# A change to a kernel

A Trainium2 kernel in raw Bass. Each change is traced through the code before it is run; then its result is given, and at the end why.

## The inputs

The reference program's inputs, by name, type and shape:

~~~text
L0_attn_hidden_states: float32 [8, 512, 128]
L0_attn_norm_w: float32 [128]
L0_attn_in_proj_w: float32 [128, 5152]
L0_attn_conv_w: float32 [3072, 4]
L0_attn_conv_b: float32 [3072]
L0_attn_dt_bias: float32 [32]
L0_attn_A_log: float32 [32]
L0_attn_D: float32 [32]
L0_attn_gate_norm_w: float32 [2048]
L0_attn_out_proj_w: float32 [2048, 128]
L0_ffn_ln1_g: float32 [128]
L0_ffn_ln1_b: float32 [128]
L0_ffn_w1: float32 [512, 128]
L0_ffn_b1: float32 [512]
L0_ffn_ln2_g: float32 [512]
L0_ffn_ln2_b: float32 [512]
L0_ffn_w2: float32 [128, 512]
L0_ffn_b2: float32 [128]
~~~

## The kernel

This version passes the check below. Parts that the changes do not touch are left out, as marked.

~~~python
from contextlib import ExitStack
import numpy as np
import concourse.bass as bass
from concourse import mybir
F32 = mybir.dt.float32
F32R = mybir.dt.float32r
BF16 = mybir.dt.bfloat16
ALU = mybir.AluOpType
ACT = mybir.ActivationFunctionType
AX_X = mybir.AxisListType.X
P = 128
NB, S, DM = 8, 512, 128
H, HP, G, NS, KW = 32, 64, 8, 64, 4
DI = H * HP
CH = S // P
NCH = NB * CH
UNITS, R = G // 2, 4
SLOTS = UNITS * R
TILES = 10
CONVS = 6
HID = 512
HT = HID // P
EPS = 1e-5
MAGIC = 1.5 * 2.0 ** 23
Z0, X0, B0, C0, DT0 = 0, DI, 2 * DI, 2 * DI + G * NS, 2 * DI + 2 * G * NS
DPROJ = DT0 + H
PLAN = [[2], [3, 4], [0, 1], [5]]
CONV_ORDER = [(q, t) for q in range(UNITS) for r in range(R) for t in PLAN[r]]
NCONV = len(CONV_ORDER)
def tap_numbers():
    found, n = {}, 0
    for q in range(UNITS):
        for r in range(R):
            for shift in range(1, KW):
                for t in PLAN[r]:
                    found[q, t, shift] = n
                    n += 1
    return found
TAP = tap_numbers()
NTAP = len(TAP)
LAG_SSD, LAG_M, LAG_STATE, LAG_Y, LAG_SUM, LAG_VAR, LAG_FACTOR, LAG_NORM, LAG_OUT = 4, 5, 6, 7, 8, 12, 13, 14, 15
NXW = 2 * (CH - 1)
SUM_SLOTS, QUANT_SLOTS, QUANT_END = (5, 6), (6, 7), 12
EARLY_STEPS = {12: -2, 13: -1, 14: 0}
XN_SLOT = 7
XO_SLOT = LAG_OUT
def back(b, n, lag):
    m = n - lag
    while m < 0:
        b, m = b - 1, m + SLOTS
    if isinstance(b, int) and not 0 <= b < NB:
        return None
    return b, m
def following(b):
    return None if isinstance(b, int) and b + 1 >= NB else b + 1
def misc_plan():
    plan = []
    for q in range(UNITS):
        for r in range(R):
            n = 4 * q + r
            plan.append((n, "xt", LAG_SSD, 0))
            plan.append((n, "s", LAG_STATE, 0))
            if r == 0:
                plan.append((n, "var", LAG_VAR, 0))
                plan += [(n, "cb", LAG_SSD, 0), (n, "cb", LAG_SSD, 1)]
            if r == 1:
                plan.append((n, "bt", LAG_M, 0))
# ... lines 68 to 73 left out
MISC = misc_plan()
DT_STEPS = 16
ROOT_STEPS = (2, 10)
EARLY_ROWS = {1: (1, 2), 2: (3, 4), 3: (5, 6, 7)}
PROJ = [(4 * q + r, t) for q in range(UNITS) for r in range(R) for t in PLAN[r] + ["z"]]
assert len(PROJ) % 2 == 0
FIRST_BANKS = (0, 4, 1, 5, 6, 7)
assert len(MISC) % 2 == 0
def log1p_series(degree=9):
    fit = np.polynomial.chebyshev.Chebyshev.interpolate(lambda x: np.log1p(0.5 + 0.5 * x) / (0.5 + 0.5 * x), degree)
    return [float(c) * 2.0 ** k for k, c in enumerate(np.polynomial.chebyshev.cheb2poly(fit.coef))]
def build(nc, hid_in, norm_w, in_w, conv_w, conv_b, dt_bias, a_log, d_skip, gnorm_w, out_w,
          ln1_g, ln1_b, w1, b1, ln2_g, ln2_b, w2, b2, out):
    ctx = ExitStack()
    with ctx:
        def sb(name, shape, dt=F32):
            return ctx.enter_context(nc.sbuf_tensor(name, shape, dt))
        def pb(name, shape, dt=F32):
            return ctx.enter_context(nc.psum_tensor(name, shape, dt))
        def sem(name):
            return ctx.enter_context(nc.semaphore(name))
# ... lines 95 to 116 left out
        dt_all = sb("dt_all", [P, NCH, H])
        spread = sb("spread", [P, R, 3, S])
        da_dram = nc.dram_tensor("decay_scratch", (H, NB * S), F32, kind="Internal").ap()
        pr_dram = nc.dram_tensor("product_scratch", (H, NB * S), F32, kind="Internal").ap()
        xn_dram = nc.dram_tensor("xn_scratch", (P, NCH, DM), F32, kind="Internal").ap()
        res_dram = nc.dram_tensor("residual_scratch", (P, NCH, DM), F32, kind="Internal").ap()
        x1_dram = nc.dram_tensor("x1_scratch", (P, NCH, DM), F32, kind="Internal").ap()
# ... lines 124 to 134 left out
        cdec = sb("cdec", [P, 4, S])
        pend = sb("pend", [P, 4, CH])
        xw = sb("xw", [P, 2, CH - 1, P])
        hpk = sb("hpk", [P, 2, CH - 1, NS])
# ... lines 139 to 146 left out
        def xn_of(ring, b):
            return ring[:, bass.ds(b % 2, 1), :].rearrange("p a s -> p (a s)")
        def chan_of(q, t):
            return 0 if t == 0 else 1 + (CONVS - 1) * (q % 2) + t - 1
        bank = [pb(f"bank{i}", [P, S]) for i in range(8)]
        proj_bank, ident_bank, misc_bank, y_bank, out_bank = bank[0:2], bank[3], bank[4:6], (bank[6], bank[2]), bank[7]
        def tile_bank(b, n, t):
            if isinstance(b, int) and b == 0 and n < R and t != "z":
                return bank[FIRST_BANKS[CONV_ORDER.index((0, t))]]
            return proj_bank[PROJ.index((n, t)) % 2]
# ... lines 157 to 205 left out
        rows_stored = [sem("rows_stored_even"), sem("rows_stored_odd")]
        spread_loaded = [sem(f"spread_loaded_{i}") for i in range(R)]
        wo_scaled = sem("wo_scaled")
        proj_ready = sem("proj_ready")
# ... lines 210 to 229 left out
        scanned = sem("scanned")
        cdec_done = sem("cdec_done")
        pend_done = sem("pend_done")
        m_done = sem("m_done")
        s_ready = sem("s_ready")
        hstep = sem("hstep")
        y_ready = sem("y_ready")
        skipped = sem("skipped")
        gated_done = sem("gated_done")
# ... lines 239 to 283 left out
        def after(eng, s, per, b, i):
            if isinstance(b, int) and b * per + i + 1 <= 0:
                return
            eng.wait_ge(s, b * per + (i + 1))
        def xdt_there(eng, b, m):
            after(eng, xdt_done, 2 * CH * SLOTS, b, 2 * CH * (m + 1) - 1)
        def raw_t(i):
            return work[:, 1024 * i:1024 * i + 1024].rearrange("p (c d) -> p c d", d=DM)
# ... lines 292 to 311 left out
        def ffn_steps(step, loop):
            step(1, 1, 0)
            with loop(1, NB // 2 - 1) as k:
                step(k * 2, 0, k)
                step(k * 2 + 1, 1, k)
            for i in range(NB - 2, NB + 2):
                step(i, i % 2, i // 2)
        def early(step, b, n):
            if b == NB and n in EARLY_STEPS:
                i = EARLY_STEPS[n]
                step(i, i % 2, i // 2)
        def there(i, shift):
            return not isinstance(i, int) or 0 <= i + shift < NB
        def reach(eng, s, value, per, more=0):
            if isinstance(value, int) and value * per + more <= 0:
                return
            eng.wait_ge(s, value * per + more)
        def tile_sources(q):
            found = []
            bsrc = raw_w2[:, P * q:P * q + P]
            csrc = raw_w2[:, G * NS + P * q:G * NS + P * q + P]
            found.append((0, (bsrc, lambda w: w[:, q, 0, :])))
            found.append((1, (csrc, lambda w: w[:, q, 1, :])))
            for t0, at in ((2, X0), (CONVS, Z0)):
                src = raw_w[:, at + 512 * q:at + 512 * q + 512].rearrange("p (a r d) -> p r a d", a=2, r=R)
                found.append((t0, (src, lambda w, t0=t0: w[:, q, t0:t0 + R, :].rearrange("p r (a d) -> p r a d", a=2))))
            return found
        NSMALL = 2 + 2 * UNITS * 4 + 4 + 4
        def misc_position(kind, n, k=0):
            return [j for j, x in enumerate(MISC) if x[0] == n and x[1] == kind][k]
        def misc_of(kind, n, k=0):
            return misc_bank[misc_position(kind, n, k) % 2][:, :]
        block = ctx.enter_context(nc.Block())
        @block.sync
        def _(sp):
            x_v = hid_in.rearrange("b (c p) d -> p (b c) d", p=P)
            for i in range(4):
                sp.dma_start(xg[i], x_v[:, 8 * i:8 * i + 8, :]).then_inc(x_loaded[i], 16)
            with nc.allow_non_contiguous_dma(reason="small parameters"):
                sp.dma_start(nw[:, :], norm_w.rearrange("(p o) -> p o", o=1)).then_inc(w2_loaded, 16)
            sp.dma_start(raw_w2, in_w[:, 4096:DPROJ]).then_inc(w2_loaded, 16)
            sp.dma_start(raw_w, in_w[:, 0:4096]).then_inc(w_loaded, 16)
            with nc.allow_non_contiguous_dma(reason="small parameters"):
                sp.dma_start(dtb[:, :], dt_bias.rearrange("(o h) -> o h", o=1).broadcast_to([P, H])).then_inc(small_loaded, 16)
                sp.dma_start(alog[:, :], a_log.rearrange("(o h) -> o h", o=1).broadcast_to([P, H])).then_inc(small_loaded, 16)
                for a in range(2):
                    half = slice(HP * a, HP * a + HP)
                    for q in range(UNITS):
                        sp.dma_start(cw[half, q, 2:CONVS, :],
                                     conv_w[0:DI].rearrange("(q a r p) k -> q a p r k", q=UNITS, a=2, r=R)[q, a]).then_inc(small_loaded, 16)
                        sp.dma_start(cb_bias[half, q, 2:CONVS],
                                     conv_b[0:DI].rearrange("(q a r p) -> q a p r", q=UNITS, a=2, r=R)[q, a]).then_inc(small_loaded, 16)
                        sp.dma_start(gnw[half, R * q:R * q + R],
                                     gnorm_w.rearrange("(q a r p) -> q a p r", q=UNITS, a=2, r=R)[q, a]).then_inc(small_loaded, 16)
                        sp.dma_start(dskip[half, R * q:R * q + R],
                                     d_skip.rearrange("(q a r) -> q a r", q=UNITS, a=2)[q, a:a + 1].broadcast_to([HP, R])).then_inc(small_loaded, 16)
                for t, at in ((0, DI), (1, DI + G * NS)):
                    sp.dma_start(cw[:, :, t, :], conv_w[at:at + G * NS].rearrange("(q p) k -> p q k", p=P)).then_inc(small_loaded, 16)
                    sp.dma_start(cb_bias[:, :, t], conv_b[at:at + G * NS].rearrange("(q p) -> p q", p=P)).then_inc(small_loaded, 16)
                sp.dma_start(fg1[:, :], ln1_g.rearrange("(p o) -> p o", o=1)).then_inc(small_loaded, 16)
                sp.dma_start(fb1[:, :], ln1_b.rearrange("(p o) -> p o", o=1)).then_inc(small_loaded, 16)
                sp.dma_start(fg2[:, :], ln2_g.rearrange("(t p) -> p t", p=P)).then_inc(small_loaded, 16)
                sp.dma_start(fb2[:, :], ln2_b.rearrange("(t p) -> p t", p=P)).then_inc(small_loaded, 16)
            for a in range(2):
                src = out_w.rearrange("(q a r p) d -> a p q r d", q=UNITS, a=2, r=R)[a]
                for q in range(UNITS):
                    sp.dma_start(w_out[HP * a:HP * a + HP, R * q:R * q + R, :], src[:, q]).then_inc(wo_loaded, 16)
            for i in range(4):
                sp.wait_ge(xn_done, i + 1)
                sp.dma_start(xn_dram[:, 8 * i:8 * i + 8, :], raw_t(i)).then_inc(xn_stored, 16)
            for i in range(4):
                sp.wait_ge(resid, i + 1)
                sp.dma_start(res_dram[:, 8 * i:8 * i + 8, :], xg[i]).then_inc(res_stored, 16)
            sp.wait_ge(res_stored, 64)
            sp.wait_ge(xn_stored, 64)
            def store_rows(i):
                sp.wait_ge(rows_ready, i + 1)
                sp.dma_start(da_dram[:, S * i:S * i + S], da_stage[i % 2]).then_inc(rows_stored[i % 2], 16)
                sp.dma_start(pr_dram[:, S * i:S * i + S], pr_stage[i % 2]).then_inc(rows_stored[i % 2], 16)
            def spread_rows(b, m):
                q, r = divmod(m, R)
                tok = bass.ds(b * S, S)
                after(sp, cdec_done, SLOTS, b, m - R)
                after(sp, pend_done, SLOTS, b, m - R)
                head = 8 * q + r
                sp.dma_start(spread[:, r, 0:2, :], da_dram[head:head + 5:4, tok].unsqueeze(0).broadcast_to([P, 2, S])).then_inc(spread_loaded[r], 16)
                for a in range(2):
                    sp.dma_start(spread[HP * a:HP * a + HP, r, 2, :],
                                 pr_dram[head + 4 * a:head + 4 * a + 1, tok].broadcast_to([HP, S])).then_inc(spread_loaded[r], 16)
            def residual_turn(b):
                if not (isinstance(b, int) and b < 2):
                    sp.wait_ge(x1_done, b - 1)
                    sp.dma_start(x1_dram[:, bass.ds((b - 2) * CH, CH), :], r_stage[:, :, :]).then_inc(x1_stored, 16)
                    sp.wait_ge(x1_stored, (b - 1) * 16)
                sp.dma_start(r_stage[:, :, :], res_dram[:, bass.ds((b - 1) * CH, CH), :]).then_inc(res_loaded, 16)
            def slot(b, n):
                if n == 0 and following(b) is not None:
                    sp.wait_ge(xnt_ready, b + 1)
                    sp.dma_start(xn_stage[:, :, :], xn_dram[:, bass.ds((b + 1) * CH, CH), :]).then_inc(staged, 16)
                if n == 2 and not (isinstance(b, int) and b == 0):
                    residual_turn(b)
                spread_rows(b, n)
            store_rows(0)
            sp.wait_ge(rows_stored[0], 32)
            for n in range(R):
                slot(0, n)
            for i in range(1, NB):
                store_rows(i)
            for k in range(2):
                sp.wait_ge(rows_stored[k], 32 * NB // 2)
            for n in range(R, SLOTS):
                slot(0, n)
            for n in range(SLOTS):
                slot(1, n)
            with sp.Fori(2, NB - 1) as b:
                for n in range(SLOTS):
                    slot(b, n)
            for n in range(SLOTS):
                slot(NB - 1, n)
            residual_turn(NB)
            sp.wait_ge(silu_done, NB * NCONV)
            sp.dma_start(qw[:, 0, :].rearrange("p (t d) -> p t d", d=DM), w1.rearrange("(t p) d -> p t d", p=P)).then_inc(q_load, 16)
            sp.dma_start(qw[:, 1, :], w2).then_inc(q_load, 16)
            def load(i, par):
                reach(sp, f_xn, i, CH, CH)
                sp.dma_start(fx[:, par, :, :], x1_dram[:, bass.ds((i + 2) * CH, CH), :]).then_inc(f_loaded[par], 16)
            def step(i, par, k):
                if there(i, 2) and not (isinstance(i, int) and i <= 1):
                    load(i, par)
            sp.wait_ge(m_done, NB * SLOTS)
            sp.wait_ge(y_ready, NB * SLOTS)
            for i in range(-2, 0):
                load(i, i % 2)
            sp.dma_start(bias1[:, :], b1.rearrange("(o h) -> o h", o=1).broadcast_to([P, HID])).then_inc(b1_load, 16)
            sp.dma_start(bias2[:, :], b2.rearrange("(o h) -> o h", o=1).broadcast_to([P, DM])).then_inc(b_load, 16)
            for i in range(0, 2):
                load(i, i % 2)
            sp.wait_ge(x1_done, NB)
            sp.dma_start(x1_dram[:, (NB - 1) * CH:NB * CH, :], r_stage[:, :, :]).then_inc(x1_stored, 16)
            sp.wait_ge(x1_stored, 16 * NB)
            sp.dma_start(fres, x1_dram).then_inc(b_load, 16)
            ffn_steps(step, sp.Fori)
            sp.wait_ge(f_stored, 16 * NB)
        @block.gpsimd
        def _(gp):
            gp.memset(ident4[:, :], 0.0).then_inc(consts, 1)
            gp.memset(neghalf[:, :], -0.5).then_inc(consts, 1)
            gp.memset(eps_c[:, :], EPS).then_inc(consts, 1)
            gp.memset(zeros, 0.0).then_inc(consts, 1)
            gp.memset(blockones[:, :], 0.0).then_inc(consts, 1)
            gp.wait_ge(consts, 5)
# ... lines 463 to 478 left out
            def slot(b, n):
# ... lines 480 to 487 left out
                if back(b, n, LAG_NORM) is not None:
# ... lines 489 to 492 left out
                    gp.tensor_tensor(gated[:, v % 2, m % R, :], gated[:, v % 2, m % R, :], rbs[:, :], ALU.mult).then_inc(normed, 1)
                if back(b, n, LAG_SSD) is not None:
                    bb, m = back(b, n, LAG_SSD)
                    if m % R == 0:
                        after(gp, silu_done, NCONV, bb, CONV_ORDER.index((m // R, 1)))
                    after(gp, spread_loaded[m % R], 48 * UNITS, bb, 48 * (m // R) + 47)
                    after(gp, y_ready, SLOTS, bb, m - R)
                    gp.tensor_tensor(cdec[:, m % R, :], spread[:, m % R, 2, :], chan[:, chan_of(m // R, 1), :], ALU.mult).then_inc(cdec_done, 1)
                ssd = back(b, n, LAG_M)
                if ssd is not None:
                    bb, m = ssd
                    mq, mr = divmod(m, R)
                    after(gp, cb_copied, 2 * UNITS, bb, 2 * mq + 1)
# ... lines 506 to 518 left out
            def step(i, par, k):
# ... lines 520 to 529 left out
                    reach(gp, f_nrm, i, CH, -CH)
                    gp.tensor_tensor(r_h, ve_h, neghalf[:, 0:CH], ALU.pow).then_inc(f_hr, 1)
                if there(i, -1):
                    if isinstance(i, int) and i == 1:
                        gp.wait_ge(b_load, 32)
                    rest = fres[:, bass.ds((i - 1) * CH, CH), :]
                    gp.tensor_tensor(rest, rest, bias2[:, :].unsqueeze(1).broadcast_to([P, CH, DM]), ALU.add).then_inc(f_xb, 1)
            for n in range(SLOTS):
                slot(0, n)
            with gp.Fori(1, NB - 1) as b:
                for n in range(SLOTS):
                    slot(b, n)
            for b in (NB - 1, NB):
                for n in range(SLOTS):
                    slot(b, n)
                    early(step, b, n)
            gp.wait_ge(xo_ready, NB)
            ffn_steps(step, gp.Fori)
        @block.scalar
        def _(act):
            for i in range(4):
                act.wait_ge(cent, i + 1)
                act.activation(raw_t(i), xc[i], ACT.Square).then_inc(sqd, 1)
            for k in range(2):
                act.wait_ge(rstep_v, ROOT_STEPS[k])
                act.activation(root, var_eps, ACT.Sqrt).then_inc(rstep_a, 1)
            for b in range(NB):
                if b == 1:
                    act.wait_ge(w2_loaded, 32)
                    act.activation(raw_w2, raw_w2, ACT.Copy, scale=nw[:, :]).then_inc(w_norm, 1)
                act.wait_ge(xn_t, b + 1)
                if b >= 2:
                    act.wait_ge(dt_mm, b - 1)
                act.activation(xn_cm[b % 2][:, :], bank[b % 2][:, :], ACT.Copy).then_inc(xn_copied, 1)
            act.wait_ge(xnt_ready, 1)
            act.activation(xn_hi[:, 0, :], bank[6][:, :], ACT.Copy).then_inc(hi_done, 1)
            act.wait_ge(dt_raw, 2)
            act.activation(wk[1], wk[0], ACT.Abs).then_inc(raw_parts, 1)
            act.wait_ge(raw_parts, 1)
            act.activation(wk[1], wk[1], ACT.Exp, scale=-1.0).then_inc(dtstep_a, 1)
            act.wait_ge(dt_aux, 2)
            act.activation(aexp[:, :, :], aexp[:, :, :], ACT.Exp).then_inc(dtstep_a, 1)
            act.wait_ge(w_loaded, 16)
            act.activation(raw_w, raw_w, ACT.Copy, scale=nw[:, :]).then_inc(w_norm, 1)
            act.wait_ge(w_norm, 2)
            for q in range(UNITS):
                for t0, src in tile_sources(q):
                    act.activation(src[1](w_hi), src[0], ACT.Copy).then_inc(whi, 1)
            act.wait_ge(wo_loaded, 16 * 2 * UNITS)
            act.wait_ge(small_loaded, NSMALL * 16)
            for k in range(SLOTS):
                act.activation(w_out[:, k, :], w_out[:, k, :], ACT.Copy, scale=gnw[:, k:k + 1]).then_inc(wo_scaled, 1)
            act.wait_ge(dtstep_v, DT_STEPS)
            act.activation(wk[4], wk[4], ACT.Exp, scale=-1.0).then_inc(dtstep_a, 1)
            act.wait_ge(dtstep_a, 3)
            act.wait_ge(xn_stored, 64)
            def rows(i):
                act.wait_ge(da_t, i + 1)
                if i >= 2:
                    act.wait_ge(rows_stored[i % 2], 32 * (i // 2))
                act.activation(da_stage[i % 2], bank[2][0:H, :], ACT.Copy).then_inc(da_copied, 1)
            rows(0)
            act.wait_ge(res_stored, 64)
            def slot(b, n):
                q, r = divmod(n, R)
                real = not (isinstance(b, int) and b == NB)
                weigh = back(b, n, LAG_M)
                if weigh is not None:
                    bb, m = weigh
                    mr = m % R
                    after(act, scanned, 2 * SLOTS, bb, 2 * m + 1)
                    xdt_there(act, bb, m)
                    after(act, s_ready, SLOTS, bb, m - 2)
                    for c in range(CH - 1):
                        for a in range(2):
                            half = slice(HP * a, HP * a + HP)
                            act.activation(xw[:, mr % 2, c, half], xdt[:, mr, P * c + HP * a:P * c + HP * a + HP], ACT.Copy,
                                           scale=lm[:, mr, a, P * c + P - 1:P * c + P]).then_inc(xw_done, 1)
                if real:
                    for t in PLAN[r]:
                        ci = CONV_ORDER.index((q, t))
                        after(act, proj_ready, NCONV, b, ci)
                        after(act, silu_done, NCONV, b, ci - 4)
                        act.activation(conv[:, ci % 4, :], tile_bank(b, n, t)[:, :], ACT.Identity,
                                       scale=cw[:, q, t, KW - 1:KW], bias=cb_bias[:, q, t:t + 1]).then_inc(acc_init, 1)
                prev = back(b, n, 1)
                if prev is not None:
                    bb, m = prev
                    pq, prr = divmod(m, R)
                    for t in PLAN[prr]:
                        i = CONV_ORDER.index((pq, t))
                        after(act, tap, NTAP, bb, TAP[pq, t, KW - 1])
                        if t == 0:
                            after(act, bt_ready, UNITS, bb, pq - 1)
                            after(act, cb_ready, 2 * UNITS, bb, 2 * (pq - 1) + 1)
                        elif t == 1:
                            after(act, cdec_done, SLOTS, bb, 4 * (pq - 2) + 3)
                        else:
                            after(act, skipped, SLOTS, bb, 4 * (pq - 2) + t - 2)
                        act.activation(chan[:, chan_of(pq, t), :], conv[:, i % 4, :], ACT.Silu).then_inc(silu_done, 1)
                ssd = back(b, n, LAG_SSD)
                if isinstance(b, int) and (b, n) == (0, LAG_SUM):
                    for k in range(2):
                        act.wait_ge(rows_stored[k], 32 * NB // 2)
                if ssd is not None:
                    bb, m = ssd
                    after(act, xt_ready, SLOTS, bb, m)
                    after(act, y_ready, SLOTS, bb, m - 4)
                    for c in range(CH):
                        for a in range(2):
                            at = P * c + HP * a
                            head = 8 * (m // R) + 4 * a + r
                            dt_h = dt_all[:, bass.ds(bb * CH + c, 1), head:head + 1].rearrange("p c h -> p (c h)")
                            act.activation(xdt[:, r, at:at + HP], misc_of("xt", n)[:, at:at + HP], ACT.Copy, scale=dt_h).then_inc(xdt_done, 1)
                yy = back(b, n, LAG_SUM)
                if yy is not None:
                    bb, m = yy
                    after(act, gated_done, SLOTS, bb, m)
                    v = m // R
                    if m % R == 0:
                        after(act, var_ready, UNITS, bb, v - 2)
                        after(act, ssum_step, 3 * UNITS, bb, 3 * v - 1)
                        dst = ssum[:, v % 2, :]
                    else:
                        after(act, ssum_step, 3 * UNITS, bb, 3 * v + m % R - 2)
                        dst = sq[:, :]
                    act.activation(dst, gated[:, v % 2, m % R, :], ACT.Square).then_inc(sq_done, 1)
                if r == 1 and back(b, n, LAG_FACTOR) is not None:
                    bb, m = back(b, n, LAG_FACTOR)
                    v = m // R
                    after(act, rstd_done, UNITS, bb, v)
                    after(act, rbc_ready, UNITS, bb, v - 1)
                    act.activation(rexp[:, :, :], rtok[:, :].unsqueeze(2).broadcast_to([P, 2 * CH, HP]), ACT.Copy).then_inc(rexp_done, 1)
                if n == XN_SLOT and following(b) is not None:
                    after(act, xnt_ready, 1, b, 1)
                    act.activation(xn_of(xn_hi, following(b)), misc_of("xn", n), ACT.Copy).then_inc(hi_done, 1)
                if n == XO_SLOT - 1 and back(b, n, SLOTS) is not None:
                    bb, _ = back(b, n, SLOTS)
                    after(act, out_step, SLOTS, bb, SLOTS - 1)
                    after(act, xo_ready, 1, bb, -1)
                    act.activation(ocm[:, :], out_bank[:, :], ACT.Copy).then_inc(out_copied, 1)
                if r == 0 and back(b, n, LAG_VAR) is not None:
                    bb, m = back(b, n, LAG_VAR)
# ... lines 673 to 677 left out
                if r == 1 and back(b, n, LAG_M) is not None:
# ... lines 679 to 681 left out
                    after(act, s_ready, SLOTS, bb, m - 1)
                    act.activation(bt[:, :, :], misc_of("bt", n).rearrange("p (c d) -> p c d", c=CH), ACT.Copy).then_inc(bt_copied, 1)
                if ssd is not None:
                    bb, m = ssd
                    after(act, z_ready, SLOTS, bb, m)
                    after(act, gated_done, SLOTS, bb, m - 4)
                    act.activation(gate[:, m % R, :], tile_bank(b, n, "z")[:, :], ACT.Silu).then_inc(gate_done, 1)
                if r == 0 and ssd is not None:
                    bb, m = ssd
                    v = m // R
                    for a in range(2):
                        after(act, cb_ready, 2 * UNITS, bb, 2 * v + a)
                        after(act, m_done, SLOTS, bb, m - 1)
                        act.activation(cbs[:, a, :], misc_of("cb", n, a), ACT.Copy).then_inc(cb_copied, 1)
                if r == 1 and back(b, n, LAG_FACTOR) is not None:
                    bb, m = back(b, n, LAG_FACTOR)
                    v = m // R
                    after(act, rbc_ready, UNITS, bb, v)
                    after(act, normed, SLOTS, bb, 4 * v - 1)
                    act.activation(rbs[:, :], misc_of("rbc", n), ACT.Copy).then_inc(rbc_copied, 1)
            def step(i, par, k):
                if there(i, 0):
# ... lines 704 to 728 left out
            for b in (NB - 1, NB):
                for n in range(SLOTS):
# ... lines 731 to 735 left out
                    if (b, n) == (NB, QUANT_END):
                        for k in range(2):
                            act.wait_ge(q_t, k + 1)
                            act.activation((w1t, w2t)[k][:, :], bank[2 + k][:, :], ACT.Copy).then_inc(q_copied, 1)
                    early(step, b, n)
            act.wait_ge(xo_ready, NB)
# ... lines 742 to 744 left out
        def _(dve):
            V = nc.vector
            for i in range(4):
# ... lines 748 to 752 left out
                V.tensor_tensor(xc[i], xg[i],
                                stat[:, 32 + 8 * i:40 + 8 * i].unsqueeze(2).broadcast_to([P, 8, DM]),
                                ALU.subtract).then_inc(cent, 1)
            for i in range(4):
# ... lines 757 to 760 left out
            def rchain(ins):
                nonlocal step
                step += 1
                ins.then_inc(rstep_v, 1)
                dve.wait_ge(rstep_v, step)
# ... lines 766 to 781 left out
            def scaled(out, i, factor):
                return V.tensor_tensor(out, xc[i], factor[:, 8 * i:8 * i + 8].unsqueeze(2).broadcast_to([P, 8, DM]), ALU.mult)
            for i in range(4):
                scaled(raw_t(i), i, r12).then_inc(xn_done, 1)
# ... lines 786 to 793 left out
            def chain(ins):
                nonlocal step
                step += 1
                ins.then_inc(dtstep_v, 1)
                dve.wait_ge(dtstep_v, step)
            dve.wait_ge(dt_mm, NB)
            raw3 = wk[0].rearrange("p (c h) -> p c h", h=H)
            for k in range(2):
                V.tensor_tensor(raw3[:, 16 * k:16 * k + 16, :], bank[2 + k][:, :].rearrange("p (c h) -> p c h", h=H),
                                dtb[:, :].unsqueeze(1).broadcast_to([P, 16, H]), ALU.add).then_inc(dt_raw, 1)
            dve.wait_ge(hi_done, 1)
            V.tensor_tensor(xn_lo[:, 0, :], bank[6][:, :], xn_hi[:, 0, :].bitcast(F32), ALU.subtract).then_inc(lo_done, 1)
            dve.wait_ge(raw_parts, 1)
            chain(V.tensor_scalar(wk[0], wk[0], 0.0, None, ALU.max))
            series = log1p_series()
            dve.wait_ge(dtstep_a, 1)
            chain(V.tensor_scalar(wk[2], wk[1], -0.5, None, ALU.add))
            chain(V.tensor_scalar(wk[3], wk[2], series[-1], None, ALU.mult))
            for c in series[-2:0:-1]:
                chain(V.scalar_tensor_tensor(out=wk[3], in0=wk[3], scalar=c, in1=wk[2], op0=ALU.add, op1=ALU.mult))
            chain(V.scalar_tensor_tensor(out=wk[3], in0=wk[3], scalar=series[0], in1=wk[1], op0=ALU.add, op1=ALU.mult))
            chain(V.tensor_tensor(dt_all[:, :, :].rearrange("p c h -> p (c h)"), wk[3], wk[0], ALU.add))
            dve.wait_ge(dtstep_a, 2)
            dve.wait_ge(resid, 4)
            w4 = wk[4].rearrange("p (c h) -> p c h", h=H)
            chain(V.tensor_tensor(w4, dt_all[:, :, :], aexp[:, 0:1, :].broadcast_to([P, NCH, H]), ALU.mult))
            chain(V.tensor_scalar(wk[4], wk[4], 200.0, None, ALU.min))
            chain(V.tensor_tensor(w4, w4, aexp[:, 1:2, :].broadcast_to([P, NCH, H]), ALU.mult))
            assert step == DT_STEPS, step
            def rows(i):
                dve.wait_ge(da_copied, i + 1)
                if i >= 2:
                    dve.wait_ge(rows_stored[i % 2], 32 * (i // 2))
                for c in range(CH):
                    tok = slice(P * c, P * c + P)
                    V.tensor_tensor_scan(pr_stage[i % 2][:, tok], da_stage[i % 2][:, tok], zeros[:, :], 1.0,
                                         ALU.mult, ALU.add).then_inc(pr_scan, 1)
                dve.wait_ge(pr_scan, CH * (i + 1))
                V.memset(da_stage[i % 2].rearrange("p (c i) -> p c i", c=CH)[:, :, 0:1], 0.0).then_inc(rows_ready, 1)
            rows(0)
            dve.wait_ge(res_stored, 64)
            dve.wait_ge(xn_stored, 64)
            def slot(b, n):
                q, r = divmod(n, R)
                real = not (isinstance(b, int) and b == NB)
                ssd, state, yy = back(b, n, LAG_SSD), back(b, n, LAG_STATE), back(b, n, LAG_Y)
                def scans():
                    bb, m = ssd
                    after(dve, y_ready, SLOTS, bb, m - 4)
                    if isinstance(bb, int) and (bb, m) == (0, 0):
                        dve.wait_ge(wlo, 4 * UNITS)
                        dve.wait_ge(ident_ready, 1)
                    after(dve, spread_loaded[m % R], 48 * UNITS, bb, 48 * (m // R) + 47)
                    for a in range(2):
                        V.tensor_tensor_scan(lm[:, m % R, a, :], spread[:, m % R, a, :], ident_bank[:, :], 0.0,
                                             ALU.mult, ALU.add).then_inc(scanned, 1)
                def taps(shift):
                    for t in PLAN[r]:
                        ci = CONV_ORDER.index((q, t))
                        if shift == 1:
                            after(dve, acc_init, NCONV, b, ci)
                        else:
                            after(dve, tap, NTAP, b, TAP[q, t, shift - 1])
                        V.scalar_tensor_tensor(out=conv[:, ci % 4, shift:S], in0=tile_bank(b, n, t)[:, 0:S - shift],
                                               scalar=cw[:, q, t, KW - 1 - shift:KW - shift],
                                               in1=conv[:, ci % 4, shift:S], op0=ALU.mult, op1=ALU.add).then_inc(tap, 1)
                def state_step(c):
                    bb, m = state
                    sbank = misc_of("s", n)
                    if c == 0:
                        after(dve, s_ready, SLOTS, bb, m)
                        after(dve, y_ready, SLOTS, bb, m - 2)
                        V.tensor_copy(hpk[:, m % 2, 0, :], sbank[:, 0:NS]).then_inc(hstep, 1)
                    else:
                        after(dve, hstep, 3 * SLOTS, bb, 3 * m + c - 1)
                        V.scalar_tensor_tensor(out=hpk[:, m % 2, c, :], in0=hpk[:, m % 2, c - 1, :],
                                               scalar=pend[:, m % R, c:c + 1], in1=sbank[:, NS * c:NS * c + NS],
                                               op0=ALU.mult, op1=ALU.add).then_inc(hstep, 1)
                def chunk_products():
                    bb, m = ssd
                    V.tensor_copy(pend[:, m % R, :].unsqueeze(2),
                                  spread[:, m % R, 2, :].rearrange("p (c i) -> p c i", c=CH)[:, :, P - 1:P]).then_inc(pend_done, 1)
                def skip():
                    bb, m = yy
                    v, mr = divmod(m, R)
                    after(dve, y_ready, SLOTS, bb, m)
                    after(dve, out_step, SLOTS, bb, m - 8)
                    V.scalar_tensor_tensor(out=gated[:, v % 2, mr, :], in0=chan[:, chan_of(v, 2 + mr), :],
                                           scalar=dskip[:, m:m + 1], in1=y_bank[m % 2][:, :],
                                           op0=ALU.mult, op1=ALU.add).then_inc(skipped, 1)
                one_tile = len(PLAN[r]) == 1
                if ssd is not None:
                    scans()
                if real:
                    taps(1)
                if state is not None and not one_tile:
                    state_step(0)
                if real:
                    taps(2)
                if state is not None:
                    state_step(0 if one_tile else 1)
                if real:
                    taps(3)
                if state is not None:
                    state_step(1 if one_tile else 2)
                if ssd is not None:
                    chunk_products()
                if state is not None and one_tile:
                    state_step(2)
                if yy is not None:
                    skip()
                if n == XN_SLOT and following(b) is not None:
                    after(dve, hi_done, 1, b, 1)
                    V.tensor_tensor(xn_of(xn_lo, following(b)), misc_of("xn", n), xn_of(xn_hi, following(b)).bitcast(F32),
                                    ALU.subtract).then_inc(lo_done, 1)
                if n == XO_SLOT and back(b, n, SLOTS) is not None:
                    bb, _ = back(b, n, SLOTS)
                    after(dve, xo_ready, 1, bb, 0)
                    dve.wait_ge(res_loaded, bb * 16 + 16)
                    xs = r_stage[:, :, :]
                    V.tensor_tensor(xs, misc_of("xo", n).rearrange("p (c d) -> p c d", d=DM), xs, ALU.add).then_inc(x1_done, 1)
            def step(i, par, k):
                def last_aggr(mv, bn, s):
                    V.bn_aggr(mv[:, CH - 1, :], bn[:, CH - 1, :]).then_inc(s, 1)
                if there(i, 2):
                    for c in range(CH):
                        if c == 0:
                            reach(dve, f_loaded[par], k, 16, 32)
                            reach(dve, f_xn, i, CH, 2 * CH)
                        else:
                            reach(dve, f_xstats, i, CH, 2 * CH + c)
                        V.bn_stats(bn_x[:, c, :], fx[:, par, c, :]).then_inc(f_xstats, 1)
                        if c > 0:
                            V.bn_aggr(mv_x[:, c - 1, :], bn_x[:, c - 1, :]).then_inc(f_xaggr, 1)
                    reach(dve, f_xstats, i, CH, 3 * CH)
                    if not there(i, 0):
                        last_aggr(mv_x, bn_x, f_xaggr)
                if there(i, 0):
                    for c in range(CH):
                        reach(dve, f_mm1, i, CH, c + 1)
                        reach(dve, f_gelu, i, CH, c + 1 - CH)
                        if isinstance(i, int) and i == 0:
                            dve.wait_ge(b1_load, 16)
                        V.tensor_tensor(fh[:, c, :], h_bank[c][:, :], bias1[:, :], ALU.add).then_inc(f_h, 1)
                        if c == 0 and there(i, 2):
                            last_aggr(mv_x, bn_x, f_xaggr)
                if there(i, -1):
                    for c in range(CH):
                        reach(dve, f_gelu, i, CH, c + 1 - CH)
                        reach(dve, f_hstats, i, CH, c - CH)
                        if c == 0:
                            reach(dve, f_nrm, i, CH, -CH)
                        V.bn_stats(bn_h[:, c, :], fge[:, 1 - par, c, :]).then_inc(f_hstats, 1)
                        if c > 0:
                            V.bn_aggr(mv_h[:, c - 1, :], bn_h[:, c - 1, :]).then_inc(f_haggr, 1)
                    reach(dve, f_hstats, i, CH)
                if there(i, 2):
                    reach(dve, f_xr, i, 1, 3)
                    reach(dve, f_t, i, 1, 2)
                    for c in range(CH):
                        V.tensor_scalar(fxn[:, c, :], fx[:, par, c, :], mv_x[:, c, 0:1], r_x[:, c:c + 1],
                                        ALU.subtract, ALU.mult).then_inc(f_xn, 1)
                        if c == 0 and there(i, -1):
                            last_aggr(mv_h, bn_h, f_haggr)
                elif there(i, -1):
                    last_aggr(mv_h, bn_h, f_haggr)
                def result():
                    if there(i, -2):
                        reach(dve, f_mm2, i, 1, -1)
                        reach(dve, f_xb, i, 1, -1)
                        place = fres[:, bass.ds((i - 2) * CH, CH), :]
                        V.tensor_tensor(place, bank[5][:, :].rearrange("p (c d) -> p c d", d=DM), place, ALU.add).then_inc(f_out, 1)
                def normalise_hidden():
                    if there(i, -1):
                        reach(dve, f_hr, i, 1)
                        for c in range(CH):
                            V.tensor_scalar(fge[:, 1 - par, c, :], fge[:, 1 - par, c, :], mv_h[:, c, 0:1], r_h[:, c:c + 1],
                                            ALU.subtract, ALU.mult).then_inc(f_nrm, 1)
# ... lines 972 to 986 left out
                def qchain(ins):
                    nonlocal qn
                    qn += 1
                    ins.then_inc(q_step, 1)
                    dve.wait_ge(q_step, qn)
# ... lines 992 to 1015 left out
        def _(pe):
            MM, TR = nc.tensor.matmul, nc.tensor.transpose
            pe.wait_ge(consts, 8)
            def transpose_xn(src, dst):
                for c in range(CH):
                    last = TR(dst[:, P * c:P * c + P], src[:, c, :], ident)
                last.then_inc(xnt_ready, 1)
            def dt_products(b):
                pe.wait_ge(xn_copied, b + 1)
                pe.wait_ge(w_norm, 1)
                for c in range(CH):
                    at = H * (CH * (b % 4) + c)
                    last = MM(bank[2 + b // 4][:, at:at + H], xn_cm[b % 2][:, P * c:P * c + P], w_dt, start=True, stop=True)
                last.then_inc(dt_mm, 1)
# ... lines 1030 to 1042 left out
            def rows(i):
                if i >= 1:
                    pe.wait_ge(da_copied, i)
                for c in range(CH):
                    at = (CH * i + c) * H
                    last = TR(bank[2][0:H, P * c:P * c + P], wk[4][:, at:at + H], ident)
                last.then_inc(da_t, 1)
            MM(ident_bank[:, :], ident, ident4[:, :], start=True, stop=True).then_inc(ident_ready, 1)
            rows(0)
            def misc_free(b, n, kind, k=0):
# ... lines 1053 to 1074 left out
                elif pkind == "s":
                    after(pe, hstep, 3 * SLOTS, wb, 3 * wm + 2)
                elif pkind == "var":
                    after(pe, var_copied, UNITS, wb, wm // R)
                elif pkind == "rbc":
                    after(pe, rbc_copied, UNITS, wb, wm // R)
                elif pkind == "xo":
                    xdt_there(pe, bb, pn - LAG_SSD)
                    after(pe, x1_done, 1, wb, 0)
            def proj_free(b, i):
                bb = b
                while True:
# ... lines 1087 to 1091 left out
                    pn, pt = PROJ[i]
                    who = back(bb, pn, LAG_SSD if pt == "z" else 0)
                    if who is not None:
                        break
# ... lines 1096 to 1113 left out
            def slot(b, n):
                q, r = divmod(n, R)
                real = not (isinstance(b, int) and b == NB)
                ssd = back(b, n, LAG_SSD)
                if isinstance(b, int) and b == 0 and r == 0:
                    pe.wait_ge(wlo, 4 * (q + 1))
# ... lines 1120 to 1122 left out
                if isinstance(b, int) and (b, n) == (0, LAG_OUT):
                    pe.wait_ge(wo_scaled, SLOTS)
                if ssd is not None:
                    bb, m = ssd
                    mq, mr = divmod(m, R)
                    after(pe, silu_done, NCONV, bb, CONV_ORDER.index((mq, 2 + mr)))
# ... lines 1129 to 1155 left out
                if yy is not None:
                    bb, m = yy
                    mr = m % R
                    after(pe, m_done, SLOTS, bb, m)
                    after(pe, hstep, 3 * SLOTS, bb, 3 * m + 2)
                    after(pe, cdec_done, SLOTS, bb, m)
                    after(pe, skipped, SLOTS, bb, m - 2)
                    for c in range(CH):
# ... lines 1164 to 1168 left out
                    for c in range(1, CH):
                        tok = slice(P * c, P * c + P)
                        for a in range(2):
                            half = slice(HP * a, HP * a + HP)
                            last = MM(y_bank[m % 2][half, tok], hpk[half, m % 2, c - 1, :], cdec[half, mr, tok], start=False, stop=(c == CH - 1))
                    last.then_inc(y_ready, 1)
                if r == 0 and back(b, n, LAG_VAR) is not None:
                    bb, m = back(b, n, LAG_VAR)
# ... lines 1177 to 1182 left out
                if r == 1 and back(b, n, LAG_M) is not None:
# ... lines 1184 to 1188 left out
                    last.then_inc(bt_ready, 1)
                if ssd is not None:
                    project(b, n, "z", ssd)
                if r == 0 and ssd is not None:
                    bb, m = ssd
                    v = m // R
                    after(pe, silu_done, NCONV, bb, CONV_ORDER.index((v, 1)))
# ... lines 1196 to 1274 left out
_INS = ["L0_attn_hidden_states", "L0_attn_norm_w", "L0_attn_in_proj_w", "L0_attn_conv_w", "L0_attn_conv_b",
# ... lines 1276 to 1278 left out
def kernel(**inputs):
# ... lines 1280 to 1283 left out
    for name in _INS:
        a = np.ascontiguousarray(inputs[name])
        arrays[f"in_{name}"] = a
        args.append(nc.dram_tensor(f"in_{name}", a.shape, mybir.dt.from_np(a.dtype), kind="ExternalInput").ap())
    out = nc.dram_tensor("out_tokens", (NB, S, DM), F32, kind="ExternalOutput").ap()
# ... lines 1289 to 1292 left out
~~~

## The check

Each version is built for the chip and then run in the instruction-level simulator with its race detector on. The run must end, and the outputs must be finite and agree with the reference within bounds. A version can fail by a data race, a semaphore race, a deadlock, NaN or inf, wrong values, a read of memory that it has not written, or a refusal by the build. The simulator fills memory that was never written with NaN and refuses most reads of bytes that still belong to an earlier tile.

## Change 1, to the kernel above

~~~diff
--- before.py
+++ after.py
@@ -392,7 +392,6 @@
                 q, r = divmod(m, R)
                 tok = bass.ds(b * S, S)
                 after(sp, cdec_done, SLOTS, b, m - R)
-                after(sp, pend_done, SLOTS, b, m - R)
                 head = 8 * q + r
                 sp.dma_start(spread[:, r, 0:2, :], da_dram[head:head + 5:4, tok].unsqueeze(0).broadcast_to([P, 2, S])).then_inc(spread_loaded[r], 16)
                 for a in range(2):
@@ -594,6 +593,12 @@
                 q, r = divmod(n, R)
                 real = not (isinstance(b, int) and b == NB)
                 weigh = back(b, n, LAG_M)
+                if back(b, n, LAG_SSD) is not None:
+                    bb, m = back(b, n, LAG_SSD)
+                    after(act, spread_loaded[r], 48 * UNITS, bb, 48 * (m // R) + 47)
+                    after(act, hstep, 3 * SLOTS, bb, 3 * (m - R) + 2)
+                    act.activation(pend[:, r, :].unsqueeze(2), spread[:, r, 2, :].rearrange("p (c i) -> p c i", c=CH)[:, :, P - 1:P],
+                                   ACT.Copy).then_inc(pend_done, 1)
                 if weigh is not None:
                     bb, m = weigh
                     mr = m % R
@@ -861,6 +866,7 @@
                     bb, m = state
                     sbank = misc_of("s", n)
                     if c == 0:
+                        after(dve, pend_done, SLOTS, bb, m)
                         after(dve, s_ready, SLOTS, bb, m)
                         after(dve, y_ready, SLOTS, bb, m - 2)
                         V.tensor_copy(hpk[:, m % 2, 0, :], sbank[:, 0:NS]).then_inc(hstep, 1)
@@ -869,10 +875,6 @@
                         V.scalar_tensor_tensor(out=hpk[:, m % 2, c, :], in0=hpk[:, m % 2, c - 1, :],
                                                scalar=pend[:, m % R, c:c + 1], in1=sbank[:, NS * c:NS * c + NS],
                                                op0=ALU.mult, op1=ALU.add).then_inc(hstep, 1)
-                def chunk_products():
-                    bb, m = ssd
-                    V.tensor_copy(pend[:, m % R, :].unsqueeze(2),
-                                  spread[:, m % R, 2, :].rearrange("p (c i) -> p c i", c=CH)[:, :, P - 1:P]).then_inc(pend_done, 1)
                 def skip():
                     bb, m = yy
                     v, mr = divmod(m, R)
@@ -896,8 +898,6 @@
                     taps(3)
                 if state is not None:
                     state_step(1 if one_tile else 2)
-                if ssd is not None:
-                    chunk_products()
                 if state is not None and one_tile:
                     state_step(2)
                 if yy is not None:
~~~

### Trace

1. The diff, in order.
   - sync `spread_rows`: removes `after(sp, pend_done, SLOTS, b, m - R)`. This touches the gate before the DMA writes into `spread[:, r, 0:3, :]`.
   - scalar `slot`: adds, for m = n - 4, waits on `spread_loaded[r]` and `hstep`. It then adds a Copy from `spread[:, r, 2, :]` (element 127 of each chunk) into `pend[:, r, :]`, incrementing `pend_done`.
   - vector `state_step`: adds a wait on `pend_done` for m before step 0.
   - vector: deletes `chunk_products`, both the definition and its call. That was the VectorE copy into `pend` with its `pend_done` increment.

2. Operands of the new activation. Input and output are both SBUF fp32 on 128 partitions, with `[P, 4, 1]` on each side. `unsqueeze(2)` gives the output that shape, and the slice 127:128 of each 128-token chunk gives the input. ScalarE may read and write SBUF. The index `r` equals `m % R` because LAG_SSD = 4 = R. No new buffer is allocated, so space is unchanged. Nothing here is refused.

3. Does the new copy read `spread` only once it is filled? It waits for `spread_loaded[m % R]` at 48 * UNITS * b + 48 * (m // R) + 48.
   - For b = 0, m = 0 that is 48: one DMA of 16 for rows 0:2 plus two of 16 for the halves.
   - For m = 4 it is 96, and for b = 0, m = 15 it is 192.
   - DMAs of the next round could add counts only after `cdec_done` for this round, and gpsimd raises that only after seeing the same full count. An early pass on partial counts is therefore excluded.

4. Can the copy overwrite a `pend` row that VectorE still reads? Row r was last used by unit m - 4, in `state_step(1)` and `state_step(2)`, with `scalar=pend[:, m % R, c:c + 1]`. The last `hstep` of that unit is number 3*(m-4)+3.
   - The new wait is `after(act, hstep, 3 * SLOTS, bb, 3 * (m - R) + 2)`. At b = 0, m = 4 it asks for `hstep >= 3`, and at m = 15 for 36.
   - For m = 3 the value is -3 + 2 + 1 = 0, so no wait is issued, and row 3 has no earlier reader. At b = 1, m = 0 it asks for 48 - 12 + 3 = 39, the end of unit 12.
   The write-after-read on `pend` closes with that line.

5. Does `state_step` see the new `pend`? The wait at c == 0 asks for `pend_done >= 16b + m + 1`. The readers c = 1 and c = 2 come later in the same VectorE queue, behind this wait. The ScalarE increment is attached to the activation itself, so it signals completion. This closes.

6. Is there a new cycle? In slot n, ScalarE waits for `hstep` of unit n - 8, which VectorE produces in its slot n - 2. VectorE in slot n waits for `pend_done` of unit n - 6, produced by ScalarE in slot n - 2. Both point backwards in slots. For the load of m = 4, ScalarE stands in slot 8. The sync queue needs all `rows_stored` and `cdec_done >= 1`. `EARLY_ROWS` names slots 1 to 3 for rows 1 to 7, though the calls are in left-out parts of the scalar and vector bodies. No cycle follows from the printed lines.

7. The removed wait: what did it order? The old `chunk_products` followed `scans()` in the same VectorE slot. ScalarE and VectorE are strict FIFO in the Trainium skill's PSUM page, and the old copy sat behind both scans. `pend_done` for m - R thus stood for two things. One was the copy's read of `spread[:, r, 2, :]`. The other was the finish of both scans, which read `spread[:, m % R, a, :]` for a = 0, 1. The sync queue now waits only for `after(sp, cdec_done, SLOTS, b, m - R)`.

8. Does `cdec_done` cover the scans by another route? The gpsimd instruction for unit m waits for `silu_done` (when m % 4 == 0), `spread_loaded`, and `y_ready` of m - 4. None of these depends on `scanned` for unit m.
   - By hand, for the load of m = 4 in b = 0: the sync queue waits for `rows_stored[0]` and `rows_stored[1]` at 128, then `cdec_done >= 1`.
   - `rows_stored` depends on VectorE `rows(0..7)`, not on the scan in VectorE slot 4.
   - `cdec_done >= 1` comes from gpsimd slot 4: `spread_loaded[0] >= 48`, `silu_done` for conv (0, 1), and nothing for y.
   - Units' `y_ready` and `m_done` need their scans, but the ones gpsimd has met by then belong to older units. The M work of unit 0 is at lag 5, one slot later.
   Gpsimd lines 480 to 487 are left out and are not guessed at. The printed conditions on the instruction give no order.

9. A middle trip, b = 3, m = 6: the load into row 2 waits for `cdec_done >= 3*16 + 3 = 51`. The scans of unit 2 in VectorE slot 6 may still be waiting on `taps`, `hstep` or PE work from the preceding slot. Nothing in the sync queue asks for `scanned >= 102`. `residual_turn` runs at n = 2 and waits for `x1_done` of the earlier batch, so it does not help. At b = 7, m = 15, the load waits for `cdec_done` of unit 11 and again not for its scans.

10. Does the DMA touch the same bytes? `sp.dma_start(spread[:, r, 0:2, :], ...)` writes exactly the rows that `V.tensor_tensor_scan(lm[:, m % R, a, :], spread[:, m % R, a, :], ...)` reads. The Trainium skill's DMA page says waits happen on the issuing sequencer and the SDMA engines just consume their queues, so only that sequencer's wait can hold the transfer. It is gone.

11. The new ScalarE read has the same gap. `spread[:, r, 2, :]` for unit 0 is read in ScalarE slot 4, and the next DMA into that region also waits only for the gpsimd reader. The sync body is otherwise printed and never names `pend_done`. This is a second unordered pair, on the fourth part of the ring as well as the first.

12. Weighing. Handing over `pend` itself is closed by `hstep` and `pend_done`, the operands are legal, and no cycle shows. The reuse of `spread` lost its order against VectorE's scans, and the new ScalarE copy was never ordered against it. Both recur for nearly every unit from m = 4 of batch 0. The forecast is that the race detector reports a DMA write into `spread` against one of these reads, ahead of any wrong value that a late scan might produce.

Verdict before the run: it fails with a data race (chance of passing: 4 in 100).

### Result

The version failed with a data race.

~~~text
RaceCondition: Single-core race (core 0)
WRITE(spread) without proper synchronization with prior op READ(spread) which is DVE instruction #121, but this WRITE is only synchronized with DVE instructions through #117. The current op is SDMA packets on HWDGE queue of SP (qSPDynamicHW) engines 0,1,2,3,4,5,6,7,8,9,10,11,12,13,14,15 (#94 on engine 0).
Prior Instruction I-5477 : DVE TensorScalarPtr wait:S[spread_loaded_0]>=48 out=[dt.float32@lm_set:[[4096, 128], [1, 512]]] in=[dt.float32@spread_set:[[6144, 128], [1, 512]], 0, dt.float32@bank3_set:[[512, 128], [1, 512]]] op0=AluOpType.mult reverse0=False op1=AluOpType.add reverse1=False apply_transpose=False is_tensor_scalar_addr=False is_scalar_tensor_tensor=True is_tensor_tensor_scan=True negate_second_output=False  update:S[scanned]++1
Current Instruction I-169 :  SP DMACopy wait:S[cdec_done]>=1 out=[dt.float32@spread_set:[[6144, 128], [512, 2], [1, 512]]] in=[dt.float32@decay_scratch_set+32768:[[0, 128], [16384, 2], [1, 512]]] queue=qSPDynamicHW mode=Copy oob_is_err=True cce_op=AluOpType.bypass single_packet=False ant_dge_precooked=True  update:S[spread_loaded_0]+=16
~~~

## Trying a fix

Steps 7, 8 and 11 found this. DVE #121, waiting for spread_loaded_0>=48, is the second scan of unit 0; the SP DMA I-169 refills row 0 after cdec_done>=1, synchronized only through #117. The load needs waits on `scanned` and on ScalarE's `pend_done`.

~~~diff
--- before.py
+++ after.py
@@ -393,4 +393,6 @@
                 tok = bass.ds(b * S, S)
                 after(sp, cdec_done, SLOTS, b, m - R)
+                after(sp, pend_done, SLOTS, b, m - R)
+                after(sp, scanned, 2 * SLOTS, b, 2 * (m - R) + 1)
                 head = 8 * q + r
                 sp.dma_start(spread[:, r, 0:2, :], da_dram[head:head + 5:4, tok].unsqueeze(0).broadcast_to([P, 2, S])).then_inc(spread_loaded[r], 16)
~~~

For unit 4 the load now asks for pend_done >= 1 and scanned >= 2, so every reader of row 0 has finished. Units 0 to 3 of batch 0 get no wait, since the count reaches at most 0. The awaited work lies in the slot four before the use, and the rows are stored earlier, so no cycle appears. The remaining risk is an order in left-out lines that rested on the old VectorE increment. Chance of passing: 90 in 100.

The patched version passed the check.

The pass confirms that the two waits supply the lost order; the patched version was not run on a chip. The cause's "the second scan of unit 0" is false: the message's input starts at offset 0 of `spread`, part 0, so it is the first scan. The patch cures the fault with only the order needed. It puts back the `pend_done` wait that the change had removed, while the copy stays on ScalarE. Neither wait was tested alone.

## Why change 1 failed

A DMA may overwrite a buffer only after every earlier reader has finished. Before the change one VectorE increment stood for three reads, because `chunk_products` ran behind both scans in a strict FIFO queue. Moved to ScalarE, `pend_done` speaks for the new copy alone.

A chip could be harmed too: the Trainium skill's DMA page has waits only on the issuing sequencer, so a late scan could read unit 4's decays. That is not run.

The trace in hindsight. The forecast was right. Steps 7, 8 and 10 decided it: the lost VectorE order, no route from `cdec_done` to the scans, and the same bytes.

One false detail is in step 11, "on the fourth part of the ring": the new read is `spread[:, r, 2, :]`, index 2 of three, so the third part. The unordered ScalarE pair found there is sound by the code, but the message does not name it. The patched version closes it with the `pend_done` wait.

The other numbers recount: 96, 192, 39, 51, 102 and 128 hold. Step 8 noted the left-out gpsimd lines, and the result shows that they did not give the missing order. Step 6's freedom from a cycle rested partly on left-out calls. The failure did not settle it, but the pass of the patched version, which has more waits, bears it out.

To carry over. When a semaphore's increment moves to another engine, list every earlier read on the old engine that a wait on it also covered, whether that wait is kept or dropped. Then check that each old reader, and the new one, is reached, directly or through other waits, by a wait on the DMA's issuing queue.
